# A change to a kernel

A Trainium2 kernel in raw Bass. Each change is traced through the code before it is run; then its result is given, and at the end why.

## The inputs

The reference program's inputs, by name, type and shape:

~~~text
L0_attn_x: float32 [1, 1024, 512]
L0_attn_wq_a: float32 [128, 512]
L0_attn_q_a_ln_w: float32 [128]
L0_attn_wq_b: float32 [4096, 128]
L0_attn_wkv_a: float32 [96, 512]
L0_attn_kv_a_ln_w: float32 [32]
L0_attn_wkv_b: float32 [6144, 32]
L0_attn_wo: float32 [512, 4096]
L0_ffn_gate_w: int32 [1376, 512]
L0_ffn_gate_s: float32 [1]
L0_ffn_up_w: int32 [1376, 512]
L0_ffn_up_s: float32 [1]
L0_ffn_down_w: int32 [512, 1376]
L0_ffn_down_s: float32 [1]
L0_c: float32 [1, 512]
L0_wmod: float32 [512, 3072]
~~~

## The kernel

This version passes the check below. Parts that the changes do not touch are left out, as marked.

~~~python
import concourse.bass as bass
from concourse import mybir
from concourse.alu_op_type import AluOpType as ALU
from contextlib import ExitStack
import math
import numpy as np
F32 = mybir.dt.float32
F32R = mybir.dt.float32r
BF16 = mybir.dt.bfloat16
I32 = mybir.dt.int32
ACT = mybir.ActivationFunctionType
AX = mybir.AxisListType
P = 128
S, D, H = 1024, 512, 32
R, L, HALF = 128, 32, 32
NOPE, VD = 64, 128
I = 1376
G, HG = 8, 4
KR = 2 * HALF + L
KD = D // P
NS = S // P
QB = 512
NQB = S // QB
# ... lines 24 to 27 left out
MASKED = -1e30
STEPS = [(qb, kt) for qb in range(NQB) for kt in range((qb + 1) * QB // P)]
# ... lines 30 to 36 stand in the diff
def maxima_parts():
    parts = []
    for qt in range(NS):
        for lo in range(0, (qt + 1) * P, 512):
# ... lines 41 to 47 stand in the diff
    return (NOPE + 2 * HALF) ** -0.5 * m * m
def width(s):
    qb, kt = STEPS[s]
    return min(QB, (qb + 1) * QB - kt * P)
def units_of(s):
    return width(s) // P
def first_tile(s):
    return (STEPS[s][0] + 1) * QB // P - units_of(s)
EXPS = [(s, i, min(2, units_of(s) - i)) for s in range(NSTEP) for i in range(0, units_of(s), 2)]
NEXP = len(EXPS)
# ... lines 58 to 63 stand in the diff
    def __init__(self, sem):
        self.c, self.small, self.rope, self.tables, self.wa = (
            sem("c_loaded"), sem("small_loaded"), sem("rope_loaded"), sem("tables_loaded"), sem("wa_loaded"))
        self.x = [sem("x_half0"), sem("x_half1")]
        self.wm = [sem(f"wmod{n}_loaded") for n in range(6)]
        self.w, self.xr, self.wv = sem("weights_loaded"), sem("x_reloaded"), sem("wv_loaded")
        self.wo = [sem("wo_even_loaded"), sem("wo_odd_loaded")]
        self.const, self.one, self.silu, self.scb = sem("constants"), sem("bias_row"), sem("silu_c"), sem("scb")
        self.m, self.mc = sem("mod_products"), sem("mod_copied")
        self.mv, self.sq, self.rs, self.xn = sem("moments"), sem("roots"), sem("rstd"), sem("x_normal")
        self.wah, self.wal = sem("wa_high"), sem("wa_low")
        self.tr, self.full, self.hi, self.lo = sem("h_turned"), sem("h_full"), sem("h_high"), sem("h_low")
        self.pj, self.ss, self.rt, self.inv = sem("projected"), sem("squares"), sem("rms_roots"), sem("rms_inverse")
# ... lines 77 to 89 stand in the diff
            sem("attn_high"), sem("attn_low"), sem("products"), sem("products_gated"), sem("residual"))
        self.mv2, self.sq2, self.rs2, self.xn2 = sem("moments2"), sem("roots2"), sem("rstd2"), sem("x_normal2")
        self.tr2, self.full2, self.hi2, self.lo2 = sem("h2_turned"), sem("h2_full"), sem("h2_high"), sem("h2_low")
        self.fw = [sem("ffn_even_loaded"), sem("ffn_odd_loaded")]
        self.fh, self.fl, self.fdh, self.fdl = sem("ffn_high"), sem("ffn_low"), sem("down_high"), sem("down_low")
        self.fg, self.fu, self.fsg, self.fhid = sem("gate"), sem("up"), sem("silu_gate"), sem("hidden")
        self.hh, self.hl = sem("hidden_high"), sem("hidden_low")
        self.y2, self.yr2, self.ot = sem("down"), sem("down_gated"), sem("out_tile")
        self.st = [sem("stored_even"), sem("stored_odd")]
class Memory:
    def __init__(self, nc):
# ... lines 101 to 108 stand in the diff
        self.cT = take("cT", [P, KD])
        self.silu_c = take("silu_c", [P, KD])
        self.ffn_s = take("ffn_s", [P, 3])
        self.mod_col = take("mod_col", [P, 4, KD])
        self.eps = take("eps", [P, 2])
# ... lines 114 to 120 stand in the diff
        rest = self.at
        self.KH = take("KH", [P, S], F32R)
        self.KL = take("KL", [P, S], F32R)
        self.V = take("V", [P, NS, L])
# ... lines 125 to 127 left out
        self.sin = take("sin", [P, S])
        self.cos = take("cos", [P, S])
        big = self.at
        self.PR = take("PR", [P, 3, HG, QB])
        self.RD = take("RD", [P, QB])
        self.inverse = take("inverse", [P, QB // L])
        self.RT = take("RT", [P, 4, 512])
        self.RE = take("RE", [P, 2, 512])
        self.WP = take("WP", [P, 2 * P])
        self.WN = take("WN", [NOPE, HG, R])
        self.WK = take("WK", [NOPE, HG, L])
# ... lines 139 to 149 stand in the diff
        self.WAL = take("WAL", [P, KD, ROWS], F32R)
        self.xn = take("xn", [P, 2, D])
# ... lines 152 to 161 left out
        self.key = take("key", [P, 2, KR])
        assert self.at <= rest
        self.at = late
        self.WI = take("WI", [P, 2, 2, KD, P], I32)
        self.DI = take("DI", [P, 2, D], I32)
        self.at = big
# ... lines 168 to 172 left out
        self.at = big
        self.DH = take("DH", [P, NCH, D], F32R)
        self.DL = take("DL", [P, NCH, D], F32R)
        self.at = rest
        self.Y2 = take("Y2", [P, 2, D])
        self.OT = take("OT", [P, 2, D])
# ... lines 179 to 193 stand in the diff
        self.HH, self.HL = [[self.hidden_part(hl, b) for b in range(2)] for hl in range(2)]
    def take(self, name, shape, dt=F32):
        size = 2 if dt == BF16 else 4
        for n in shape[1:]:
            size *= n
        offset = self.at
        self.at += (size + 31) // 32 * 32
# ... lines 201 to 207 stand in the diff
        return self.key[:, b].rearrange("p (n c) -> p c n", c=3)
    def slot(self, s):
        qb, kt = STEPS[s]
# ... lines 211 to 226 stand in the diff
        places += [(0.06 + 0.1 * m, ("fold", m), 1.3) for m in range(G)]
        places += [(0.3 + 0.3 * n, ("gate", n), 2.5) for n in range(2)]
    else:
        places += maxima_places()
# ... lines 231 to 261 stand in the diff
    places += [(place + 0.15, (name[0], name[1], "next"), 0) for place, name, _ in QUERY_PLACES]
    places += [(0.1 + 0.35 * n + 0.08 * k, ("modrow", n, k), 0) for n in range(2) for k in range(KD)]
    return [name for _, name, _ in sorted(places, key=lambda x: x[0])]
TABLES = [window_table(w) for w in range(G)]
PROLOGUE = prologue_table()
BANKED = ("w", "even", "odd", "lat", "part", "rows", "den", "fold")
def side_turns():
    order = [(name[0], 0) + name[1:] for _, name, _ in QUERY_PLACES]
# ... lines 270 to 280 stand in the diff
    kind = name[0]
    g = w + 2 if kind in ("w", "even", "odd", "lat", "split") else w + 1 if kind in ("part", "join", "rows") else w
    if kind in ("den", "inv", "norm") and name[1] == 1:
        g = w - 1
    return (kind, g) + name[1:]
TURN = side_turns()
DEN0 = {w: TURN[("den", w, 0)] for w in range(G)}
# ... lines 288 to 295 stand in the diff
        sp.dma_start(M.PR[:, n % 3], t["wmod"][MOD_ORDER[n]]).then_inc(S_.wm[n], 16)
    def load_weights(g):
        if g > 0:
            sp.wait_ge(S_.wl, g)
# ... lines 300 to 315 stand in the diff
            sp.wait_ge(S_.side, TURN[("fold", G - 1, m - 2)] + 1)
        sp.dma_start(M.WO[m % 2], t["wo"][m].rearrange("p (h d) -> p h d", h=HG)).then_inc(S_.wo[m % 2], 16)
# ... lines 318 to 325 left out
    for dst, name in ((M.lnq, "lnq"), (M.lnkv, "lnkv"), (M.ffn_s, "ffn_s")):
        sp.dma_start(dst[:], t[name]).then_inc(S_.small, 16)
    sp.dma_start(M.rope_k[:], t["rope_k"]).then_inc(S_.rope, 16)
    for n in (2, 3, 4):
        load_mod(n)
    sp.dma_start(M.cos[:], t["cos"]).then_inc(S_.tables, 16)
# ... lines 332 to 353 stand in the diff
    load_chunk(1)
    for ch in range(2, NCH):
        sp.wait_ge(S_.fl, ch - 1)
        sp.wait_ge(S_.fdl, ch - 1)
# ... lines 358 to 364 left out
def pe_program(nc, M, PS, S_):
# ... lines 366 to 378 left out
        ins = pe.matmul(PS[:, 3 + n, :], M.scb[:, k, :], M.PR[:, (4 + n) % 3, k, :], start=(k == 0), stop=(k == KD - 1))
# ... lines 380 to 389 left out
    def project_inputs(st):
# ... lines 391 to 396 left out
        for n, (h, w) in enumerate(((M.hH, M.WAH), (M.hL, M.WAH), (M.hH, M.WAL))):
            for k in range(KD):
                ins = pe.matmul(PS[:, 2 + b, 0:ROWS], h[:, b, k, :], w[:, k, :], start=(n == 0 and k == 0),
                                stop=(n == 2 and k == KD - 1))
        ins.then_inc(S_.pj, 1)
    def turn_latents(st):
# ... lines 403 to 405 left out
            pe.wait_ge(S_.ql, st - 1)
        pe.transpose(PS[:, 4 + b, 0:P], M.qn[:, b, :], M.ident[:])
# ... lines 408 to 414 stand in the diff
        pe.wait_ge(S_.w, 48 * (g + 1))
        for h in ((0, 1), (2,), (3,))[i]:
            ins = pe.matmul(bank[:, h * L:(h + 1) * L], M.WN[:, h, :], M.WK[:, h, :], start=True, stop=True)
        ins.then_inc(S_.side, 1)
    def project_queries(kind, g, hf):
        block = ("even", "odd", "lat").index(kind)
        cols = slice(hf * 512, hf * 512 + 512)
        bank = side_bank(TURN[(kind, g, hf)])
        pe.wait_ge(S_.wl, g + 1)
        for k, (w, q) in enumerate(((M.WH, M.QNH), (M.WL, M.QNH), (M.WH, M.QNL))):
            ins = pe.matmul(bank, w[:, block * P:(block + 1) * P], q[:, cols], start=(k == 0), stop=(k == 2))
        ins.then_inc(S_.side, 1)
    def maxima_part(g, k):
# ... lines 428 to 436 stand in the diff
            ins = pe.matmul(corner, M.identb[:], M.maskb[:].unsqueeze(1).broadcast_to([P, n, P]), start=False, stop=True)
        ins.then_inc(S_.side, 1)
# ... lines 439 to 451 stand in the diff
        pe.wait_ge(S_.wv, 16)
        pe.wait_ge(S_.wo[m % 2], 16 * (m // 2 + 1))
        for h in range(HG):
            ins = pe.matmul(bank[h * L:(h + 1) * L, :], M.WV[:, m, h, :], M.WO[m % 2][:, h, :], start=True, stop=True)
        ins.then_inc(S_.side, 1)
    def side(key):
        kind, g = key[0:2]
        if kind == "w":
            fold_nope(g, key[2])
        elif kind in ("even", "odd", "lat"):
            project_queries(kind, g, key[2])
        elif kind == "part":
            maxima_part(g, key[2])
        elif kind == "rows":
            maxima_rows(g)
        elif kind == "den":
            denominator(g, key[2])
        elif kind == "fold":
            fold_values(key[2])
    def scores(w, s, i):
        qb, kt = STEPS[s]
        e = FIRST_EXP[s] + i // 2
        turn = NEXP * w + e
        if i % 2 == 0 and turn >= 2:
            pe.wait_ge(S_.p, turn - 1)
# ... lines 477 to 490 stand in the diff
        qb, kt = STEPS[s]
        wd = width(s)
        pe.wait_ge(S_.p, NEXP * w + LAST_EXP[s] + 1)
        if kt == 0 and 2 * w + qb > 0:
            pe.wait_ge(S_.o, 2 * w + qb)
        for h in range(HG):
            ins = pe.matmul(PS[h * L:(h + 1) * L, 4, QB - wd:QB], M.V[:, kt, :], M.slot(s)[:, h, 0:wd],
                            start=(kt == 0), stop=(kt == blocks_of(qb) - 1))
        ins.then_inc(S_.pv, 1)
# ... lines 500 to 504 left out
    for st in range(NS + 3):
        if st < NS:
            turn_inputs(st)
        if 0 <= st - 1 < NS:
# ... lines 509 to 515 stand in the diff
    columns = [(n, d) for n in (2, 3) for d in range(KD)]
    for _, name, _ in QUERY_PLACES:
# ... lines 518 to 523 left out
    for name in PROLOGUE:
        if name[0] == "modrow":
            mod_rows(name[1], name[2])
        else:
# ... lines 528 to 548 stand in the diff
        pe.wait_ge(S_.al, st + 1)
        if st >= 2:
            pe.wait_ge(S_.yr, st - 1)
        for n, (a, w) in enumerate(((M.AH, M.MH), (M.AL, M.MH), (M.AH, M.ML))):
            for g in range(G):
                ins = pe.matmul(PS[:, b, :], a[:, b, g, :], w[:, g, :], start=(n == 0 and g == 0), stop=(n == 2 and g == G - 1))
        ins.then_inc(S_.y, 1)
    def turn_hidden(st):
        b = st % 2
        pe.wait_ge(S_.xn2, st + 1)
        if st >= 2:
            pe.wait_ge(S_.full2, st - 1)
# ... lines 561 to 567 stand in the diff
            turn_hidden(st - 1)
    def gate_up(ch):
# ... lines 570 to 573 left out
        for w, hf in ((0, 0), (1, 0), (0, 1), (1, 1)) if ch == 0 else ((0, 0), (0, 1), (1, 0), (1, 1)):
            if ch == 0 and w == 0:
                pe.wait_ge(S_.lo2, NS // 2 * (hf + 1))
            for n, (a, h) in enumerate(((M.FH, M.h2H), (M.FL, M.h2H), (M.FH, M.h2L))):
                for k in range(KD):
                    ins = pe.matmul(PS[0:m, 4 * b + 2 * w + hf, :], a[:, b, w, k, 0:m],
# ... lines 580 to 603 left out
def act_program(nc, t, M, PS, S_):
    act = nc.scalar
    xt = t["x"].rearrange("(n p) d -> p n d", p=P)
    for hf in range(2):
# ... lines 608 to 613 left out
    for hf in range(2):
# ... lines 615 to 631 left out
        bank = PS[:, 2 + b, :]
# ... lines 633 to 640 left out
    def latents_high(st):
        b = st % 2
        cols = slice(st * P, (st + 1) * P)
        bank = PS[:, 4 + b, :]
# ... lines 645 to 647 left out
    for st in range(NS + 3):
# ... lines 649 to 651 left out
            roots(st - 2)
        if 0 <= st - 3 < NS:
# ... lines 654 to 666 stand in the diff
        if key[0] == "w" and key[2] == 2:
            weights_high(key[1])
        elif key[0] == "split":
            split_high(key[1], key[2])
    def exponentials(w, e):
        s, i, n = EXPS[e]
        qb, kt = STEPS[s]
        turn = NEXP * w + e
        act.wait_ge(S_.sc, turn + 1)
        if i == 0 and kt == 0:
            if w > 0:
                act.wait_ge(S_.side, (DEN0, DEN1)[qb][w - 1] + 1)
        elif i == 0:
            j = ADDS.index(s)
            before = NSTEP * w + ADDS[j - 2] - (NSTEP if j < 2 else 0)
# ... lines 682 to 688 stand in the diff
    def empty(w, qb):
        act.wait_ge(S_.pv, NSTEP * w + (4 if qb == 0 else NSTEP))
        act.activation(M.out_of(w, qb), PS[:, 4, :], ACT.Copy).then_inc(S_.o, 1)
    for _, name, _ in QUERY_PLACES:
        side((name[0], 0) + name[1:])
    for name in PROLOGUE:
        if name[-1] == "next":
# ... lines 696 to 720 stand in the diff
            act.wait_ge(S_.y, st - 1)
        act.activation(M.AH[:, st % 2], M.attn[:, :, st * P:(st + 1) * P], ACT.Copy).then_inc(S_.ah, 1)
# ... lines 723 to 726 left out
    def modulate2(st):
# ... lines 728 to 731 left out
        for d in range(KD):
            ins = act.activation(M.full2[:, b, d, :], PS[:, 2 + b, d * P:(d + 1) * P], ACT.Identity,
                                 scale=M.mod_col[:, 2, d:d + 1], bias=M.mod_col[:, 3, d:d + 1])
# ... lines 735 to 741 stand in the diff
            attn_high(st + 1)
        if st > 0:
# ... lines 744 to 793 left out
def dve_program(nc, M, PS, S_):
    dve = nc.vector
    n_mv = 0
    for hf in range(2):
# ... lines 798 to 804 left out
        dve.reciprocal(M.rstd[:, half], M.rstd[:, half]).then_inc(S_.rs, 1)
    dve.wait_ge(S_.small, 48)
# ... lines 807 to 813 stand in the diff
        dve.wait_ge(S_.m, n + 1)
        dve.tensor_scalar(M.mod_col[:, n, :], dst, 1.0 if n % 2 == 0 else 0.0, None, ALU.add).then_inc(S_.mc, 1)
# ... lines 816 to 836 left out
        bank = PS[:, 2 + b, :]
# ... lines 838 to 853 left out
        cols = slice(st * P, (st + 1) * P)
        bank = PS[:, 4 + b, :]
# ... lines 856 to 869 left out
    def weights_folded(g, i):
        turn = TURN[("w", g, i)]
        h0, h1 = ((0, 2), (2, 3), (3, 4))[i]
        if i == 0:
            dve.wait_ge(S_.w, 48 * (g + 1))
            if g > 0:
                dve.wait_ge(S_.wl, g)
# ... lines 877 to 883 stand in the diff
        half = 2 * g + hf
        dve.wait_ge(S_.side, turn + 1)
# ... lines 886 to 900 stand in the diff
            dve.tensor_tensor(M.RE[:, 1, :], M.RT[:, 2, :], M.RT[:, 3, :], ALU.add).then_inc(S_.re, 1)
# ... lines 902 to 946 stand in the diff
                      M.inverse[:].unsqueeze(2).broadcast_to([P, QB // L, L])).then_inc(S_.rd, 1)
    def fold_copied(m):
        turn = TURN[("fold", G - 1, m)]
        dve.wait_ge(S_.side, turn + 1)
        if m == 0:
            dve.wait_ge(S_.sc, NEXP * (G - 1))
# ... lines 953 to 959 stand in the diff
        dve.scalar_tensor_tensor(out=size, in0=gate[:], scalar=-1.0, in1=gate[:], op0=ALU.mult, op1=ALU.max).then_inc(S_.gt, 1)
        dve.tensor_scalar(twice, gate[:], 0.0, 2.0, ALU.is_ge, ALU.mult).then_inc(S_.gt, 1)
# ... lines 962 to 966 left out
    def side(key):
        kind, g = key[0:2]
        if kind == "w":
            weights_folded(g, key[2])
        elif kind == "even":
            even(g, key[2])
        elif kind == "odd":
            odd(g, key[2])
        elif kind == "lat":
            latent(g, key[2])
        elif kind == "split" and g == 0:
            split_low_first(key[2])
        elif kind == "part":
            part_reduced(g, key[2])
        elif kind == "join":
            join(g)
        elif kind == "rows":
            rows_copied(g)
        elif kind == "den":
            sums_copied(g, key[2])
        elif kind == "inv":
            invert(g, key[2])
        elif kind == "fold":
            fold_copied(key[2])
        elif kind == "gate":
            floor_gate(key[2])
    def add(w, s):
        qb, kt = STEPS[s]
        wd = width(s)
        j = ADDS.index(s)
        dve.wait_ge(S_.p, NEXP * w + LAST_EXP[s] + 1)
# ... lines 998 to 1006 stand in the diff
        side((name[0], 0) + name[1:])
        if len(columns) > 4:
            n, d = columns.pop(0)
# ... lines 1010 to 1012 left out
    for name in PROLOGUE:
        if name[0] == "modrow":
            if name[2] == KD - 1:
                gate_copied(name[1])
# ... lines 1017 to 1037 stand in the diff
                          ALU.subtract).then_inc(S_.al, 1)
    def gated(st):
# ... lines 1040 to 1124 left out
def pool_program(nc, M, S_):
# ... lines 1126 to 1142 left out
    pool.memset(M.identb[:], 0.0).then_inc(S_.mask, 1)
    pool.memset(M.maskb[:], 0.0).then_inc(S_.mask, 1)
    pool.wait_ge(S_.mask, 2)
    pool.affine_select(out=M.identb[:], in_=M.identb[:], compare_op=ALU.not_equal, fill=1.0, base=0,
# ... lines 1147 to 1164 stand in the diff
    def normalise(w, qb):
        pool.wait_ge(S_.o, 2 * w + qb + 1)
        pool.wait_ge(S_.rd, 2 * (2 * w + qb + 1))
        pool.tensor_tensor(M.out_of(w, qb), M.out_of(w, qb), M.RD[:], ALU.mult).then_inc(S_.no, 1)
    def side(key):
        kind, g = key[0:2]
        if kind == "w" and key[2] == 2:
            weights_low(g)
        elif kind == "odd" and g > 0:
            rotate(g, key[2])
        elif kind == "split" and g > 0:
# ... lines 1176 to 1213 stand in the diff
        pool.wait_ge(S_.yr, st + 1)
        pool.tensor_tensor(M.x1[:, st, :], M.x1[:, st, :], M.Y[:, st % 2], ALU.add).then_inc(S_.yg, 1)
        if st > 0:
            pool.wait_ge(S_.hi2, st)
            cols = slice((st - 1) * P, st * P)
# ... lines 1219 to 1221 left out
    cols = slice((NS - 1) * P, NS * P)
# ... lines 1223 to 1230 left out
def build(nc, t, out):
    with ExitStack() as top:
        S_ = Signals(lambda name: top.enter_context(nc.semaphore(name)))
        PS = top.enter_context(nc.psum_tensor("PS", [P, 8, 512], F32))
        M = Memory(nc)
# ... lines 1236 to 1248 left out
    keep = 1.0 - ramp
    extra = 1.0 / base ** (np.arange(0, dim, 2, dtype=np.float32) / dim)
    inv = extra / factor * (1.0 - keep) + extra * keep
# ... lines 1252 to 1272 left out
        "cos": np.tile(cosT, (4, 1)),
        "sin": np.tile(sinT, (4, 1)),
# ... lines 1275 to 1295 left out
~~~

## The check

Each version is built for the chip and then run in the instruction-level simulator with its race detector on. The run must end, and the outputs must be finite and agree with the reference within bounds. A version can fail by a data race, a semaphore race, a deadlock, NaN or inf, wrong values, a read of memory that it has not written, or a refusal by the build. The simulator fills memory that was never written with NaN and refuses most reads of bytes that still belong to an earlier tile. The race detector takes semaphore waits and drains, with what follows from them, as order. Queue order serves between TensorE's matmuls and transposes, except in the row-tile case below; on another engine it does not order a compute instruction's write after an earlier compute instruction's read, whatever the distance. It also counts as data races, when nothing orders them, two engines on one PSUM bank and 32-partition quadrant, reads included; two matmuls from different row tiles of one tiling mode into one bank and quadrant; and two Pool instructions in which different Q7 cores both read or both write the same 16 partitions, the cores being counted from each operand's start partition. A wait on an engine's compute instruction covers its earlier compute instructions. Most reads of SBUF or PSUM bytes last written under another tensor's name are refused, padding included.

## Change 1, to the kernel above

~~~diff
--- before.py
+++ after.py
@@ -30,7 +30,6 @@
 NSTEP = len(STEPS)
 ADDS = [s for s in range(NSTEP) if STEPS[s][1] > 0]
 NADD = len(ADDS)
-POOL_HEADS = 2
 ROWS = R + KR + 2 * HALF
 KV = R + 2 * HALF
 MOD_ORDER = [1, 0, 4, 3, 2, 5]
@@ -41,7 +40,7 @@
             w = min(512, (qt + 1) * P - lo)
             n = 512 // w
             parts += [(qt, lo, w, h, n) for h in range(0, HG, n)]
-    return sorted(parts, key=lambda part: part[3] + part[4])
+    return sorted(parts, key=lambda part: (part[0] >= NS // 2, part[3] + part[4]))
 PARTS = maxima_parts()
 def softmax_scale():
     m = 0.1 * math.log(128.0) + 1.0
@@ -58,6 +57,15 @@
 FIRST_EXP = [min(e for e in range(NEXP) if EXPS[e][0] == s) for s in range(NSTEP)]
 LAST_EXP = [max(e for e in range(NEXP) if EXPS[e][0] == s) for s in range(NSTEP)]
 DIAGONALS = [s for s in range(NSTEP) if first_tile(s) == STEPS[s][1]]
+UNITS = [(s, i) for s in range(NSTEP) for i in range(units_of(s))]
+NUNIT = len(UNITS)
+VALUE_LAG, ADD_LAG = 3, 2
+def due(n, lag):
+    return [((n - lag) // NUNIT * -1, s) for s in range(NSTEP) if UNITS.index((s, units_of(s) - 1)) == (n - lag) % NUNIT]
+VALUES = [due(n, VALUE_LAG) for n in range(NUNIT)]
+SUMS = [due(n, ADD_LAG) for n in range(NUNIT)]
+LATE_VALUES = [s for n in range(NUNIT) for ago, s in VALUES[n] if ago]
+LATE_SUMS = [s for n in range(NUNIT) for ago, s in SUMS[n] if ago]
 def blocks_of(qb):
     return (qb + 1) * QB // P
 class Signals:
@@ -77,13 +85,13 @@
         self.cr, self.kr, self.t2 = sem("latents_read"), sem("key_made"), sem("latents_turned")
         self.qh, self.ql = sem("latents_high"), sem("latents_low")
         self.wf, self.wh, self.wl = sem("w_folded"), sem("w_high"), sem("w_low")
-        self.side, self.free = sem("side_filled"), sem("side_free")
+        self.side, self.free = sem("side_filled"), [sem(f"side_bank{b}_free") for b in range(3)]
         self.re, self.th, self.lh, self.tl = sem("rotated"), sem("rot_high"), sem("latent_high"), sem("rot_low")
-        self.q = [sem(f"q_sent{h}") for h in range(HG)]
+        self.q = [[sem(f"q_half{hf}_sent{h}") for h in range(HG)] for hf in range(2)]
         self.nm, self.nd = sem("maxima_joined"), sem("maxima_sent")
         self.mask = sem("masks")
         self.sc, self.p, self.pv = sem("scores"), sem("weights"), sem("values")
-        self.ad, self.ae = sem("pool_added"), sem("dve_added")
+        self.ad = sem("added")
         self.o, self.rd, self.no = sem("values_copied"), sem("sums_inverted"), sem("values_normal")
         self.mh, self.gt = sem("fold_high"), sem("gate_floor")
         self.ah, self.al, self.y, self.yr, self.yg = (
@@ -101,8 +109,9 @@
         self.nc = nc
         self.at = 16512
         take = self.take
+        self.identr = nc.alloc_sbuf_tensor_at("identr", [P, P], F32R, offset=self.at)
         self.ident = take("ident", [P, P])
-        self.ones = take("ones", [P, P])
+        self.ones = take("ones", [P, L])
         self.gate_a = take("gate_a", [P, D])
         self.gate_b = take("gate_b", [P, D])
         self.lnq = take("lnq", [P, 1])
@@ -114,7 +123,7 @@
         self.stats = take("stats", [P, NS, 6])
         self.mv = take("mv", [P, NS, 2])
         self.rstd = take("rstd", [P, NS])
-        self.Q = take("Q", [P, 2, 2, HG, S], F32R)
+        self.Q = take("Q", [P, 2, 2, NQB, HG, QB], F32R)
         self.TQ = take("TQ", [P, 3, 2, S], F32R)
         wide = self.at
         self.wide = take("wide", [P, NC, S])
@@ -139,11 +148,12 @@
         self.WF = take("WF", [P, 3 * P])
         self.WH = take("WH", [P, 3 * P], F32R)
         self.WL = take("WL", [P, 3 * P], F32R)
-        self.NMa = take("NMa", [P, HG, NS])
+        self.NMa = take("NMa", [P, 2, HG, NS // 2])
         self.NMb = take("NMb", [P, HG, NS // 2])
         self.NM = take("NM", [HG * NS, P], F32R)
         self.identb = take("identb", [P, P], BF16)
         self.maskb = take("maskb", [P, P], BF16)
+        self.mask = take("mask", [P, P], F32R)
         self.at = wide
         self.WA = take("WA", [P, KD, ROWS])
         self.WAH = take("WAH", [P, KD, ROWS], F32R)
@@ -179,15 +189,16 @@
         assert self.at <= late
         self.x1 = self.TQ[:, 0:2].bitcast(F32).rearrange("p b l (n d) -> p (b l n) d", d=D)
         self.wo_slot = self.TQ[:, 2].bitcast(F32)
-        self.MH = self.Q[:, 0, 0].rearrange("p h (n d) -> p (h n) d", d=D)
-        self.ML = self.Q[:, 0, 1].rearrange("p h (n d) -> p (h n) d", d=D)
-        self.h2H, self.h2L = self.Q[:, 1, 0], self.Q[:, 1, 1]
+        self.MH = self.Q[:, 0, 0].rearrange("p f h q -> p (f h) q")
+        self.ML = self.Q[:, 0, 1].rearrange("p f h q -> p (f h) q")
+        self.h2H, self.h2L = [self.Q[:, 1, hl].rearrange("p f h q -> p (f h q)").rearrange("p (k s) -> p k s", s=S)
+                              for hl in range(2)]
         self.attn = self.wide[:, 0:G, :]
         self.SUM = [self.wide[:, G:G + 2, :].rearrange("p c (h q) -> p (c h) q", q=QB), self.PR[:, 2]]
         self.scb = self.RD[:].rearrange("p (k n) -> p k n", k=KD)
         self.WO = [self.RT[:], self.wo_slot.rearrange("p l (n d) -> p (l n) d", d=D)]
         self.WV = self.RE[:].rearrange("p a (g h l) -> p (a g) h l", h=HG, l=L)
-        self.FH, self.FL = [self.Q[:, 0, hl].rearrange("p h s -> p (h s)")
+        self.FH, self.FL = [self.Q[:, 0, hl].rearrange("p f h q -> p (f h q)")
                             .rearrange("p (b w k m) -> p b w k m", b=2, w=2, k=KD) for hl in range(2)]
         self.SG = self.wo_slot[:, 0, :]
         self.hid_rest = self.wo_slot[:, 1, :]
@@ -201,7 +212,7 @@
         assert self.at <= 229344, name
         return self.nc.alloc_sbuf_tensor_at(name, shape, dt, offset=offset)
     def hidden_part(self, hl, b):
-        whole = self.Q[:, b, hl].rearrange("p h s -> p (h s)")
+        whole = self.Q[:, b, hl].rearrange("p f h q -> p (f h q)")
         lo = whole.shape[1] // 2 if b == 0 else 0
         return whole[:, lo:lo + NCH * P].rearrange("p (c n) -> p c n", n=P)
     def key_parts(self, b):
@@ -211,16 +222,16 @@
         return self.SUM[qb] if kt == 0 else self.PR[:, ADDS.index(s) % 2]
     def out_of(self, g, qb):
         return self.attn[:, g, qb * QB:(qb + 1) * QB]
-QUERY_PLACES = [(0.13, ("w", 0), 0.5), (0.14, ("w", 1), 0.15), (0.15, ("w", 2), 0.15), (0.25, ("even", 0), 1.2),
-                (0.28, ("odd", 0), 1.2), (0.36, ("lat", 0), 1.3), (0.40, ("split", 0), 0.0),
-                (0.54, ("even", 1), 1.2), (0.57, ("odd", 1), 1.2), (0.65, ("lat", 1), 1.3), (0.75, ("split", 1), 0.0)]
-WINDOW_US = 56.0
+QUERY_PLACES = [(0.10, ("w", 0), 0.5), (0.105, ("w", 1), 0.15), (0.11, ("w", 2), 0.15), (0.26, ("even", 0), 1.2),
+                (0.29, ("odd", 0), 1.2), (0.34, ("lat", 0), 1.3), (0.38, ("split", 0), 0.0),
+                (0.47, ("even", 1), 1.2), (0.50, ("odd", 1), 1.2), (0.55, ("lat", 1), 1.3), (0.60, ("split", 1), 0.0)]
+WINDOW_US = 57.0
 SLACK = 0.04
 def maxima_places():
     cost = [0.14 + w * n / 960 for _, _, w, _, n in PARTS]
-    begin, end = 0.1, 0.80
+    begin, end = 0.04, 0.78
     places = [(begin + (end - begin) * sum(cost[:k]) / sum(cost), ("part", k), cost[k]) for k in range(len(PARTS))]
-    return places + [(end + 0.01, ("join",), 0.1), (end + 0.02, ("rows",), 0.3)]
+    return places + [(end + 0.02, ("join",), 0.1), (end + 0.07, ("rows",), 0.3)]
 def window_table(w):
     places = []
     if w == G - 1:
@@ -231,31 +242,22 @@
         if w < G - 2:
             places += QUERY_PLACES
     if w > 0:
-        places += [(0.09, ("den", 1), 0.7), (0.10, ("inv", 1), 0.8), (0.17, ("norm", 1), 0.0)]
-    total = sum(width(s) for s in range(NSTEP))
-    table = {}
-    place = free = 0.0
-    for s in range(NSTEP + 1):
-        spots = [(("s", s, i), 3 * P / 4, None) for i in range(units_of(s))] if s < NSTEP else []
-        if s > 0:
-            if s == NSTEP:
-                spots.append(("last", 0, 1))
-            spots.append((("v", s - 1), width(s - 1) / 8, None))
-        if s == NSTEP:
-            spots.append(("end", 0, 0))
-        for spot, cost, keep in spots:
-            if spot[0] == "v" and s - 1 in ADDS:
-                free = max(free, place) + ((HG - POOL_HEADS) * width(s - 1) / 850 + 0.07) / WINDOW_US
-            place += cost / total
-            places.sort(key=lambda x: x[0])
-            names = table.setdefault(spot, [])
-            while places and (len(places) > keep if keep is not None else max(places[0][0], free - SLACK) <= place):
-                _, name, busy = places.pop(0)
-                names.append(name)
-                free = max(free, place) + busy / WINDOW_US
-        if s == 4:
-            places.append((place + 0.04, ("den", 0), 0.7))
-            places += [(place + 0.05, ("inv", 0), 0.8), (place + 0.12, ("norm", 0), 0.0)]
+        places += [(0.15, ("den", 1), 0.7), (0.16, ("inv", 1), 0.8), (0.24, ("norm", 1), 0.0)]
+    places += [(0.42, ("den", 0), 0.7), (0.43, ("inv", 0), 0.8), (0.50, ("norm", 0), 0.0)]
+    places.sort(key=lambda x: x[0])
+    table = []
+    free = 0.0
+    for n in range(NUNIT):
+        place = (n + 1) / NUNIT
+        for ago, s in SUMS[n]:
+            if s in ADDS:
+                free = max(free, place) + (HG * width(s) / 960 + 0.07) / WINDOW_US
+        names = []
+        while places and (n == NUNIT - 1 or max(places[0][0], free - SLACK) <= place):
+            _, name, busy = places.pop(0)
+            names.append(name)
+            free = max(free, place) + busy / WINDOW_US
+        table.append(names)
     return table
 def prologue_table():
     places = [(place, name, 0) for place, name, _ in maxima_places()]
@@ -270,11 +272,8 @@
     for name in PROLOGUE:
         order.append((name[0], 1, name[1]) if name[-1] == "next" else (name[0], 0) + name[1:])
     for w in range(G):
-        for s in range(NSTEP + 1):
-            units = [("s", s, i) for i in range(units_of(s))] if s < NSTEP else ["last"]
-            for spot in units + [("v", s - 1)]:
-                order += [of_window(w, name) for name in TABLES[w].get(spot, [])]
-        order += [of_window(w, name) for name in TABLES[w]["end"]]
+        for names in TABLES[w]:
+            order += [of_window(w, name) for name in names]
     order.append(("den", G - 1, 1))
     return {key: n for n, key in enumerate(key for key in order if key[0] in BANKED)}
 def of_window(w, name):
@@ -288,8 +287,12 @@
 DEN1 = {w: TURN[("den", w, 1)] for w in range(G)}
 def bank_of(turn):
     return 5 + turn % 3
+def freed(key):
+    return TURN[key] // 3 + 1
 def sp_program(nc, t, out, M, S_):
     sp = nc.sync
+    def wait_free(engine, key):
+        engine.wait_ge(S_.free[TURN[key] % 3], freed(key))
     def load_mod(n):
         if n >= 3:
             sp.wait_ge(S_.m, n - 2)
@@ -300,16 +303,17 @@
         sp.dma_start(M.WP[:], t["wq_pe"][g]).then_inc(S_.w, 16)
         sp.dma_start(M.WN[:].rearrange("p h r -> p (h r)"), t["wq_nope"][g]).then_inc(S_.w, 16)
         sp.dma_start(M.WK[:].rearrange("p h r -> p (h r)"), t["wk"][g]).then_inc(S_.w, 16)
-    def send_queries(g):
-        sp.wait_ge(S_.tl, 2 * (g + 1))
+    def send_queries(g, hf):
+        cols = slice(hf * QB, hf * QB + QB)
+        sp.wait_ge(S_.tl, 2 * g + hf + 1)
         if g > 1:
-            sp.wait_ge(S_.sc, NEXP * (g - 1))
+            sp.wait_ge(S_.sc, NEXP * (g - 2) + (FIRST_EXP[4] if hf == 0 else NEXP))
         for h in range(HG):
-            sp.dma_start(M.Q[0:KR, g % 2, :, h, :].bitcast(F32),
-                         M.TQ[h * L:(h + 1) * L].bitcast(F32)).then_inc(S_.q[h], 16)
+            sp.dma_start(M.Q[0:KR, g % 2, :, hf, h, :].bitcast(F32),
+                         M.TQ[h * L:(h + 1) * L, :, :, cols].bitcast(F32)).then_inc(S_.q[hf][h], 16)
     def send_maxima(g):
-        sp.wait_ge(S_.free, TURN[("rows", g)] + 1)
-        sp.dma_start(M.Q[KR:KR + 1, g % 2, 0, :, :].rearrange("p h (n q) -> p (h n) q", q=P).bitcast(F32),
+        wait_free(sp, ("rows", g))
+        sp.dma_start(M.Q[KR:KR + 1, g % 2, 0].rearrange("p f h (n q) -> p (f h n) q", q=P).bitcast(F32),
                      M.NM[:].bitcast(F32)).then_inc(S_.nd, 16)
     def load_wo(m):
         if m >= 2:
@@ -332,22 +336,29 @@
     sp.dma_start(M.sin[:], t["sin"]).then_inc(S_.tables, 16)
     load_weights(0)
     sp.wait_ge(S_.one, 1)
-    send_queries(0)
+    send_queries(0, 0)
+    send_queries(0, 1)
     load_weights(1)
     load_mod(5)
+    send_queries(1, 0)
     send_maxima(0)
-    for w in range(G - 1):
+    for w in range(G):
         if w < G - 2:
             load_weights(w + 2)
-        send_queries(w + 1)
+        if w < G - 1:
+            send_queries(w + 1, 1)
+        if w < G - 2:
+            send_queries(w + 2, 0)
         if w == G - 2:
-            for h in range(HG):
-                sp.wait_ge(S_.q[h], 16 * G)
+            for hf in range(2):
+                for h in range(HG):
+                    sp.wait_ge(S_.q[hf][h], 16 * G)
             sp.dma_start(M.x1, t["x"].rearrange("(n p) d -> p n d", p=P)).then_inc(S_.xr, 16)
             sp.dma_start(M.RE[:].rearrange("p a b -> p (a b)"), t["wv"]).then_inc(S_.wv, 16)
             load_wo(0)
             load_wo(1)
-        send_maxima(w + 1)
+        if w < G - 1:
+            send_maxima(w + 1)
     for m in range(2, G):
         load_wo(m)
     load_chunk(0)
@@ -408,7 +419,7 @@
         pe.transpose(PS[0:KR, 4 + b, P:2 * P], M.key[:, b, :], M.ident[:]).then_inc(S_.t2, 1)
     def side_bank(turn):
         if turn >= 3:
-            pe.wait_ge(S_.free, turn - 2)
+            pe.wait_ge(S_.free[turn % 3], turn // 3)
         return PS[:, bank_of(turn), :]
     def fold_nope(g, i):
         bank = side_bank(TURN[("w", g, i)])
@@ -428,9 +439,10 @@
         qt, lo, w, h0, n = PARTS[k]
         bank = side_bank(TURN[("part", g, k)])
         diagonal = (qt + 1) * P == lo + w
+        qs = slice(qt % 4 * P, qt % 4 * P + P)
         for i in range(n):
-            pe.wait_ge(S_.q[h0 + i], 16 * (g + 1))
-            ins = pe.matmul(bank[:, i * w:(i + 1) * w], M.Q[0:KR, g % 2, 0, h0 + i, qt * P:(qt + 1) * P],
+            pe.wait_ge(S_.q[qt // 4][h0 + i], 16 * (g + 1))
+            ins = pe.matmul(bank[:, i * w:(i + 1) * w], M.Q[0:KR, g % 2, 0, qt // 4, h0 + i, qs],
                             M.KH[0:KR, lo:lo + w], start=(i == 0), stop=(i == n - 1 and not diagonal))
         if diagonal:
             corner = bank[:, 0:n * w].rearrange("p (h k) -> p h k", k=w)[:, :, w - P:]
@@ -439,13 +451,12 @@
     def maxima_rows(g):
         bank = side_bank(TURN[("rows", g)])
         pe.wait_ge(S_.nm, g + 1)
-        pe.transpose(bank[0:HG * NS, 0:P], M.NMa[:].rearrange("p h n -> p (h n)"), M.ident[:]).then_inc(S_.side, 1)
+        pe.transpose(bank[0:HG * NS, 0:P], M.NMa[:].rearrange("p f h n -> p (f h n)"), M.ident[:]).then_inc(S_.side, 1)
     def denominator(w, qb):
         bank = side_bank((DEN0, DEN1)[qb][w])
         pe.wait_ge(S_.ad, NADD * w + (3 if qb == 0 else NADD))
-        pe.wait_ge(S_.ae, NADD * w + (3 if qb == 0 else NADD))
         for h in range(HG):
-            ins = pe.matmul(bank[h * L:(h + 1) * L, :], M.ones[:, 0:L], M.SUM[qb][:, h, :], start=True, stop=True)
+            ins = pe.matmul(bank[h * L:(h + 1) * L, :], M.ones[:], M.SUM[qb][:, h, :], start=True, stop=True)
         ins.then_inc(S_.side, 1)
     def fold_values(m):
         bank = side_bank(TURN[("fold", G - 1, m)])
@@ -477,14 +488,15 @@
         if s == 0 and i == 0:
             pe.wait_ge(S_.nd, 16 * (w + 1))
         ks = slice(kt * P, (kt + 1) * P)
-        qs = slice((first_tile(s) + i) * P, (first_tile(s) + i + 1) * P)
+        q0 = (first_tile(s) + i) * P - qb * QB
+        qs = slice(q0, q0 + P)
         dst = PS[:, 2 * (turn % 2) + i % 2, :]
-        pe.matmul(dst, M.KH[0:KR + 1, ks], M.Q[0:KR + 1, w % 2, 0, :, qs], start=True, stop=False)
-        pe.matmul(dst, M.KL[0:KR, ks], M.Q[0:KR, w % 2, 0, :, qs], start=False, stop=False)
         diagonal = i == 0 and s in DIAGONALS
-        ins = pe.matmul(dst, M.KH[0:KR, ks], M.Q[0:KR, w % 2, 1, :, qs], start=False, stop=not diagonal)
+        pe.matmul(dst, M.KH[0:KR + 1, ks], M.Q[0:KR + 1, w % 2, 0, qb, :, qs], start=True, stop=False)
+        pe.matmul(dst, M.KL[0:KR, ks], M.Q[0:KR, w % 2, 0, qb, :, qs], start=False, stop=False)
+        ins = pe.matmul(dst, M.KH[0:KR, ks], M.Q[0:KR, w % 2, 1, qb, :, qs], start=False, stop=not diagonal)
         if diagonal:
-            ins = pe.matmul(dst, M.maskb[:], M.identb[:].unsqueeze(1).broadcast_to([P, HG, P]), start=False, stop=True)
+            ins = pe.matmul(dst, M.mask[:], M.identr[:].unsqueeze(1).broadcast_to([P, HG, P]), start=False, stop=True)
         if i + 1 == EXPS[e][1] + EXPS[e][2]:
             ins.then_inc(S_.sc, 1)
     def values(w, s):
@@ -509,7 +521,7 @@
             project_inputs(st - 1)
         if 0 <= st - 3 < NS:
             turn_latents(st - 3)
-    pe.wait_ge(S_.mask, 4)
+    pe.wait_ge(S_.mask, 5)
     pe.wait_ge(S_.one, 1)
     pe.wait_ge(S_.ql, NS)
     pe.wait_ge(S_.scb, 1)
@@ -528,21 +540,15 @@
             side((name[0], 1, name[1]) if name[-1] == "next" else (name[0], 0) + name[1:])
     pe.wait_ge(S_.mc, 6)
     for w in range(G):
-        for s in range(NSTEP + 1):
-            if s < NSTEP:
-                for i in range(units_of(s)):
-                    scores(w, s, i)
-                    for name in TABLES[w].get(("s", s, i), []):
-                        side(of_window(w, name))
-            if s == NSTEP:
-                for name in TABLES[w]["last"]:
-                    side(of_window(w, name))
-            if s > 0:
-                values(w, s - 1)
-                for name in TABLES[w].get(("v", s - 1), []):
-                    side(of_window(w, name))
-        for name in TABLES[w]["end"]:
-            side(of_window(w, name))
+        for n, (s, i) in enumerate(UNITS):
+            scores(w, s, i)
+            for ago, before in VALUES[n]:
+                if ago <= w:
+                    values(w - ago, before)
+            for name in TABLES[w][n]:
+                side(of_window(w, name))
+    for s in LATE_VALUES:
+        values(G - 1, s)
     denominator(G - 1, 1)
     def products(st):
         b = st % 2
@@ -561,7 +567,8 @@
         for d in range(KD):
             ins = pe.transpose(PS[:, 2 + b, d * P:(d + 1) * P], M.xn2[:, b, d * P:(d + 1) * P], M.ident[:])
         ins.then_inc(S_.tr2, 1)
-    pe.wait_ge(S_.free, len(TURN))
+    for b in range(3):
+        pe.wait_ge(S_.free[b], (len(TURN) + 2 - b) // 3)
     for st in range(NS):
         products(st)
         if st > 0:
@@ -654,13 +661,14 @@
             latents_high(st - 3)
     def weights_high(g):
         act.wait_ge(S_.wf, g + 1)
-        act.wait_ge(S_.free, TURN[("w", g, 2)] + 1)
+        for i in range(3):
+            act.wait_ge(S_.free[TURN[("w", g, i)] % 3], freed(("w", g, i)))
         act.activation(M.WH[:], M.WF[:], ACT.Copy).then_inc(S_.wh, 1)
     def split_high(g, hf):
         cols = slice(hf * 512, hf * 512 + 512)
-        if hf == 0 and g > 0:
+        if g > 0:
             for h in range(HG):
-                act.wait_ge(S_.q[h], 16 * g)
+                act.wait_ge(S_.q[hf][h], 16 * g)
         act.wait_ge(S_.re, 2 * (2 * g + hf) + 2)
         act.activation(M.TQ[:, 0:2, 0, cols], M.RE[:], ACT.Copy).then_inc(S_.th, 1)
     def side(key):
@@ -682,7 +690,6 @@
             if before > 0:
                 act.wait_ge(S_.pv, before + 1)
                 act.wait_ge(S_.ad, NADD * w + j - 1)
-                act.wait_ge(S_.ae, NADD * w + j - 1)
         banks = PS[:, 2 * (turn % 2):2 * (turn % 2) + n, :].rearrange("p u (h q) -> p u h q", q=P)
         tiles = M.slot(s)[:, :, i * P:(i + n) * P].rearrange("p h (u q) -> p u h q", q=P)
         act.activation(tiles, banks, ACT.Exp).then_inc(S_.p, 1)
@@ -696,25 +703,16 @@
             side((name[0], 1, name[1]))
     act.wait_ge(S_.mc, 6)
     for w in range(G):
-        for s in range(NSTEP + 1):
-            if s < NSTEP:
-                for i in range(units_of(s)):
-                    e = FIRST_EXP[s] + i // 2
-                    if i + 1 == EXPS[e][1] + EXPS[e][2]:
-                        exponentials(w, e)
-                    for name in TABLES[w].get(("s", s, i), []):
-                        side(of_window(w, name))
-            if s == NSTEP:
-                for name in TABLES[w]["last"]:
-                    side(of_window(w, name))
-            if s > 0:
-                for name in TABLES[w].get(("v", s - 1), []):
-                    side(of_window(w, name))
-            if s == 4:
-                empty(w, 0)
-        for name in TABLES[w]["end"]:
-            side(of_window(w, name))
-        empty(w, 1)
+        for n, (s, i) in enumerate(UNITS):
+            e = FIRST_EXP[s] + i // 2
+            if i + 1 == EXPS[e][1] + EXPS[e][2]:
+                exponentials(w, e)
+            for ago, before in VALUES[n]:
+                if ago <= w and before in (3, NSTEP - 1):
+                    empty(w - ago, STEPS[before][0])
+            for name in TABLES[w][n]:
+                side(of_window(w, name))
+    empty(G - 1, 1)
     def attn_high(st):
         act.wait_ge(S_.no, 2 * (G - 1) + st * P // QB + 1)
         if st >= 2:
@@ -735,7 +733,6 @@
         ins.then_inc(S_.full2, 1)
     act.wait_ge(S_.pv, NSTEP * G)
     act.wait_ge(S_.ad, NADD * G)
-    act.wait_ge(S_.ae, NADD * G)
     attn_high(0)
     for st in range(NS):
         if st < NS - 1:
@@ -807,7 +804,8 @@
     dve.wait_ge(S_.const, 5)
     dve.wait_ge(S_.silu, 1)
     for k in range(KD):
-        ins = dve.tensor_scalar(M.scb[:, k, :], M.ones[:], M.silu_c[:, k:k + 1], None, ALU.mult)
+        ins = dve.tensor_scalar(M.scb[:, k, :].rearrange("p (n l) -> p n l", l=L),
+                                M.ones[:].unsqueeze(1).broadcast_to([P, P // L, L]), M.silu_c[:, k:k + 1], None, ALU.mult)
     ins.then_inc(S_.scb, 1)
     dve.tensor_scalar(M.lnq[:], M.lnq[:], softmax_scale(), None, ALU.mult)
     def mod_copied(n, dst):
@@ -877,7 +875,7 @@
             dve.tensor_scalar(M.WF[:, 0:2 * P], M.WP[:], M.lnq[:], None, ALU.mult).then_inc(S_.wf, 1)
         dve.wait_ge(S_.side, turn + 1)
         dve.tensor_scalar(M.WF[:, 2 * P + h0 * L:2 * P + h1 * L], PS[:, bank_of(turn), h0 * L:h1 * L], M.lnq[:], None,
-                          ALU.mult).then_inc(S_.free, 1)
+                          ALU.mult).then_inc(S_.free[turn % 3], 1)
     def even(g, hf):
         turn = TURN[("even", g, hf)]
         cols = slice(hf * 512, hf * 512 + 512)
@@ -886,15 +884,15 @@
         if half > 0:
             dve.wait_ge(S_.re, 2 * half)
         dve.tensor_tensor(M.RT[:, 0, :], PS[:, bank_of(turn), :], M.cos[:, cols], ALU.mult)
-        dve.tensor_tensor(M.RT[:, 3, :], PS[:, bank_of(turn), :], M.sin[:, cols], ALU.mult).then_inc(S_.free, 1)
+        dve.tensor_tensor(M.RT[:, 3, :], PS[:, bank_of(turn), :], M.sin[:, cols], ALU.mult).then_inc(S_.free[turn % 3], 1)
     def odd(g, hf):
         turn = TURN[("odd", g, hf)]
         cols = slice(hf * 512, hf * 512 + 512)
         dve.wait_ge(S_.side, turn + 1)
         dve.tensor_tensor(M.RT[:, 1, :], PS[:, bank_of(turn), :], M.sin[:, cols], ALU.mult)
-        dve.tensor_tensor(M.RT[:, 2, :], PS[:, bank_of(turn), :], M.cos[:, cols], ALU.mult).then_inc(S_.free, 1)
+        dve.tensor_tensor(M.RT[:, 2, :], PS[:, bank_of(turn), :], M.cos[:, cols], ALU.mult).then_inc(S_.free[turn % 3], 1)
         if g == 0:
-            dve.wait_ge(S_.free, turn + 1)
+            dve.wait_ge(S_.free[turn % 3], freed(("odd", g, hf)))
             if hf == 1:
                 dve.wait_ge(S_.tl, 1)
             dve.tensor_tensor(M.RE[:, 0, :], M.RT[:, 0, :], M.RT[:, 1, :], ALU.subtract).then_inc(S_.re, 1)
@@ -902,45 +900,46 @@
     def latent(g, hf):
         turn = TURN[("lat", g, hf)]
         cols = slice(hf * 512, hf * 512 + 512)
-        if hf == 0 and g > 0:
+        if g > 0:
             for h in range(HG):
-                dve.wait_ge(S_.q[h], 16 * g)
+                dve.wait_ge(S_.q[hf][h], 16 * g)
         dve.wait_ge(S_.side, turn + 1)
         dve.tensor_copy(M.TQ[:, 2, 0, cols], PS[:, bank_of(turn), :]).then_inc(S_.lh, 1)
         dve.wait_ge(S_.lh, 2 * g + hf + 1)
         dve.tensor_tensor(M.TQ[:, 2, 1, cols], PS[:, bank_of(turn), :], M.TQ[:, 2, 0, cols].bitcast(F32),
-                          ALU.subtract).then_inc(S_.free, 1)
+                          ALU.subtract).then_inc(S_.free[turn % 3], 1)
     def split_low_first(hf):
         cols = slice(hf * 512, hf * 512 + 512)
-        dve.wait_ge(S_.free, TURN[("lat", 0, hf)] + 1)
+        dve.wait_ge(S_.free[TURN[("lat", 0, hf)] % 3], freed(("lat", 0, hf)))
         dve.wait_ge(S_.th, hf + 1)
         dve.tensor_tensor(M.TQ[:, 0:2, 1, cols], M.RE[:], M.TQ[:, 0:2, 0, cols].bitcast(F32),
                           ALU.subtract).then_inc(S_.tl, 1)
     def part_reduced(g, k):
         qt, lo, w, h0, n = PARTS[k]
         turn = TURN[("part", g, k)]
-        dst = M.NMb[:, h0:h0 + n, qt - NS // 2] if lo > 0 else M.NMa[:, h0:h0 + n, qt]
+        dst = M.NMb[:, h0:h0 + n, qt % 4] if lo > 0 else M.NMa[:, qt // 4, h0:h0 + n, qt % 4]
         dve.wait_ge(S_.side, turn + 1)
         dve.tensor_reduce(dst, PS[:, bank_of(turn), 0:n * w].rearrange("p (h k) -> p h k", k=w), axis=AX.X, op=ALU.max,
-                          negate=True).then_inc(S_.free, 1)
+                          negate=True).then_inc(S_.free[turn % 3], 1)
     def join(g):
-        dve.wait_ge(S_.free, TURN[("part", g, len(PARTS) - 1)] + 1)
-        dve.tensor_tensor(M.NMa[:, :, NS // 2:], M.NMa[:, :, NS // 2:], M.NMb[:], ALU.min).then_inc(S_.nm, 1)
+        for k in (len(PARTS) - 3, len(PARTS) - 2, len(PARTS) - 1):
+            dve.wait_ge(S_.free[TURN[("part", g, k)] % 3], freed(("part", g, k)))
+        dve.tensor_tensor(M.NMa[:, 1], M.NMa[:, 1], M.NMb[:], ALU.min).then_inc(S_.nm, 1)
     def rows_copied(g):
         turn = TURN[("rows", g)]
         dve.wait_ge(S_.side, turn + 1)
         if g > 0:
             dve.wait_ge(S_.nd, 16 * g)
-        dve.tensor_copy(M.NM[:], PS[0:HG * NS, bank_of(turn), 0:P]).then_inc(S_.free, 1)
+        dve.tensor_copy(M.NM[:], PS[0:HG * NS, bank_of(turn), 0:P]).then_inc(S_.free[turn % 3], 1)
     def sums_copied(w, qb):
         turn = (DEN0, DEN1)[qb][w]
         dve.wait_ge(S_.side, turn + 1)
         if 2 * w + qb > 0:
             dve.wait_ge(S_.no, 2 * w + qb)
-        dve.transpose(M.RD[:], PS[:, bank_of(turn), :]).then_inc(S_.free, 1)
+        dve.transpose(M.RD[:], PS[:, bank_of(turn), :]).then_inc(S_.free[turn % 3], 1)
     def invert(w, qb):
         half = 2 * w + qb
-        dve.wait_ge(S_.free, (DEN0, DEN1)[qb][w] + 1)
+        dve.wait_ge(S_.free[(DEN0, DEN1)[qb][w] % 3], freed(("den", w, qb)))
         dve.reciprocal(M.inverse[:], M.RD[:].rearrange("p (n l) -> p n l", l=L)[:, :, 0]).then_inc(S_.rd, 1)
         dve.wait_ge(S_.rd, 2 * half + 1)
         dve.transpose(M.RD[:].rearrange("p (n l) -> p n l", l=L),
@@ -953,7 +952,7 @@
         dve.tensor_copy(M.MH[:, m, :], PS[:, bank_of(turn), :]).then_inc(S_.mh, 1)
         dve.wait_ge(S_.mh, m + 1)
         dve.tensor_tensor(M.ML[:, m, :], PS[:, bank_of(turn), :], M.MH[:, m, :].bitcast(F32),
-                          ALU.subtract).then_inc(S_.free, 1)
+                          ALU.subtract).then_inc(S_.free[turn % 3], 1)
     def floor_gate(n):
         gate = (M.gate_a, M.gate_b)[n]
         size, twice = M.cos[:, 0:D], M.cos[:, D:2 * D]
@@ -998,9 +997,9 @@
         if kt == 1:
             dve.wait_ge(S_.pv, NSTEP * w + s)
         if NADD * w + j > 0:
-            dve.wait_ge(S_.ae, NADD * w + j)
-        sums = M.SUM[qb][:, POOL_HEADS:, QB - wd:QB]
-        dve.tensor_tensor(sums, sums, M.slot(s)[:, POOL_HEADS:, 0:wd], ALU.add).then_inc(S_.ae, 1)
+            dve.wait_ge(S_.ad, NADD * w + j)
+        sums = M.SUM[qb][:, :, QB - wd:QB]
+        dve.tensor_tensor(sums, sums, M.slot(s)[:, :, 0:wd], ALU.add).then_inc(S_.ad, 1)
     dve.wait_ge(S_.tables, 32)
     columns = [(n, d) for n in (2, 3) for d in range(KD)]
     for _, name, _ in QUERY_PLACES:
@@ -1017,21 +1016,14 @@
         else:
             side((name[0], 1, name[1]) if name[-1] == "next" else (name[0], 0) + name[1:])
     for w in range(G):
-        for s in range(NSTEP + 1):
-            if s < NSTEP:
-                for i in range(units_of(s)):
-                    for name in TABLES[w].get(("s", s, i), []):
-                        side(of_window(w, name))
-            if s == NSTEP:
-                for name in TABLES[w]["last"]:
-                    side(of_window(w, name))
-            if s > 0:
-                if s - 1 in ADDS:
-                    add(w, s - 1)
-                for name in TABLES[w].get(("v", s - 1), []):
-                    side(of_window(w, name))
-        for name in TABLES[w]["end"]:
-            side(of_window(w, name))
+        for n in range(NUNIT):
+            for ago, s in SUMS[n]:
+                if ago <= w and s in ADDS:
+                    add(w - ago, s)
+            for name in TABLES[w][n]:
+                side(of_window(w, name))
+    for s in LATE_SUMS:
+        add(G - 1, s)
     def attn_low(st):
         dve.wait_ge(S_.ah, st + 1)
         dve.tensor_tensor(M.AL[:, st % 2], M.attn[:, :, st * P:(st + 1) * P], M.AH[:, st % 2].bitcast(F32),
@@ -1147,18 +1139,21 @@
                        pattern=[[-1, P]], channel_multiplier=1).then_inc(S_.mask, 1)
     pool.affine_select(out=M.maskb[:], in_=M.maskb[:], compare_op=ALU.is_ge, fill=MASKED, base=0,
                        pattern=[[-1, P]], channel_multiplier=1).then_inc(S_.mask, 1)
+    pool.wait_ge(S_.mask, 4)
+    pool.tensor_copy(M.mask[:], M.maskb[:]).then_inc(S_.mask, 1)
     def weights_low(g):
         pool.wait_ge(S_.wh, g + 1)
         pool.tensor_tensor(M.WL[:], M.WF[:], M.WH[:].bitcast(F32), ALU.subtract).then_inc(S_.wl, 1)
     def rotate(g, hf):
         half = 2 * g + hf
-        pool.wait_ge(S_.free, TURN[("odd", g, hf)] + 1)
+        for kind in ("even", "odd"):
+            pool.wait_ge(S_.free[TURN[(kind, g, hf)] % 3], freed((kind, g, hf)))
         pool.wait_ge(S_.tl, half)
         pool.tensor_tensor(M.RE[:, 0, :], M.RT[:, 0, :], M.RT[:, 1, :], ALU.subtract).then_inc(S_.re, 1)
         pool.tensor_tensor(M.RE[:, 1, :], M.RT[:, 2, :], M.RT[:, 3, :], ALU.add).then_inc(S_.re, 1)
     def split_low(g, hf):
         cols = slice(hf * 512, hf * 512 + 512)
-        pool.wait_ge(S_.free, TURN[("lat", g, hf)] + 1)
+        pool.wait_ge(S_.free[TURN[("lat", g, hf)] % 3], freed(("lat", g, hf)))
         pool.wait_ge(S_.th, 2 * g + hf + 1)
         pool.tensor_tensor(M.TQ[:, 0:2, 1, cols], M.RE[:], M.TQ[:, 0:2, 0, cols].bitcast(F32),
                            ALU.subtract).then_inc(S_.tl, 1)
@@ -1176,38 +1171,15 @@
             split_low(g, key[2])
         elif kind == "norm":
             normalise(g, key[2])
-    def add(w, s):
-        qb, kt = STEPS[s]
-        wd = width(s)
-        j = ADDS.index(s)
-        pool.wait_ge(S_.p, NEXP * w + LAST_EXP[s] + 1)
-        if kt == 1:
-            pool.wait_ge(S_.pv, NSTEP * w + s)
-        if NADD * w + j > 0:
-            pool.wait_ge(S_.ad, NADD * w + j)
-        sums = M.SUM[qb][:, 0:POOL_HEADS, QB - wd:QB]
-        pool.tensor_tensor(sums, sums, M.slot(s)[:, 0:POOL_HEADS, 0:wd], ALU.add).then_inc(S_.ad, 1)
     for _, name, _ in QUERY_PLACES:
         side((name[0], 0) + name[1:])
     for name in PROLOGUE:
         if name[-1] == "next":
             side((name[0], 1, name[1]))
     for w in range(G):
-        for s in range(NSTEP + 1):
-            if s < NSTEP:
-                for i in range(units_of(s)):
-                    for name in TABLES[w].get(("s", s, i), []):
-                        side(of_window(w, name))
-            if s == NSTEP:
-                for name in TABLES[w]["last"]:
-                    side(of_window(w, name))
-            if s > 0:
-                if s - 1 in ADDS:
-                    add(w, s - 1)
-                for name in TABLES[w].get(("v", s - 1), []):
-                    side(of_window(w, name))
-        for name in TABLES[w]["end"]:
-            side(of_window(w, name))
+        for n in range(NUNIT):
+            for name in TABLES[w][n]:
+                side(of_window(w, name))
     normalise(G - 1, 1)
     pool.wait_ge(S_.xr, 16)
     for st in range(NS):
~~~

### Trace

1. The hunks in order.
- `POOL_HEADS` removed; `PARTS` sorted with query tiles 0 to 3 first.
- New `UNITS`, `due`, `VALUES`, `SUMS`, `LATE_VALUES`, `LATE_SUMS`.
- `free` becomes three semaphores, `q` becomes 2 × 4, `ae` removed.
- `identr` (F32R) allocated at the offset of `ident`; `ones` shrinks to [P, 32].
- `Q` becomes [P, 2, 2, NQB, HG, QB]; `NMa` reshaped; new `mask` (F32R); views `MH`, `ML`, `h2H`, `h2L`, `FH`, `FL`, `hidden_part` adapted.
- `QUERY_PLACES`, `maxima_places`, `window_table`, `side_turns` rescheduled; `freed` added.
- SP: `send_queries(g, hf)`, `send_maxima`, new issue order.
- PE: `side_bank`, `maxima_part`, `maxima_rows`, `denominator`; the diagonal matmul in `scores` reads `M.mask` and `M.identr`; `mask` wait 5; lagged main loop; final `free` waits.
- ACT: `weights_high`, `split_high`, `ae` waits removed, lagged loop.
- DVE: `scb` from broadcast `ones`; increments on `free[turn % 3]`; `add` covers all heads on `ad`; lagged loop.
- Pool: copy into `mask`; `free` waits; `add` removed.

2. Lag arithmetic. `STEPS` has 4 + 8 = 12 steps. Widths are 512, 384, 256, 128 for qb 0, and 512 five times then 384, 256, 128 for qb 1. Units: 4, 3, 2, 1, 4, 4, 4, 4, 4, 3, 2, 1, so NUNIT = 36. Last units: 3, 6, 8, 9, 13, 17, 21, 25, 29, 32, 34, 35. Values fall at last + 3: s10 at n = 1 and s11 at n = 2 of the next window (ago = 1), so `LATE_VALUES` = [10, 11]. Sums fall at last + 2: s10 at n = 0, s11 at n = 1, `LATE_SUMS` = [10, 11]. Both are in `ADDS`, so `ADDS.index(s)` in the tail `add` succeeds. NADD = 10, NEXP = 20.

3. Slot reuse against lagged values. `ADDS` = [1,2,3,5,...,11], slot `PR[:, j % 2]`. Does the first exponential of step s wait for values that PE issues too late? It waits `pv >= before + 1` for the step two ADDS back.
- s = 3: scores at n = 9, needs values(1), issued at n = 9 directly after them. values(1) needs `p` of step 1 only. Closed.
- s = 5: exponential at n = 15, needs values(2) at n = 11.
- s = 11: n = 35, needs values(9), 32 + 3 = 35, after the scores of n = 35.
- s = 1 of window w: n = 5, needs values(w−1, 10) at n = 1.
The `ad` wait for s = 3 is j − 1 = 1, add(1) at n = 8. None of these forms a cycle.

4. kt == 0 exponentials. Step 0, exponential at n = 1, waits for `DEN0[w-1]`, placed at 0.42 of the previous window. Step 4, exponential at n = 11, waits for `DEN1[w-1]`, placed at 0.15, that is n = 5 at the earliest. Could `free - SLACK` delay it past the point where PE stalls? PE waits `p >= turn - 1` for that exponential at n = 14. DVE load up to there: adds of about 1.1, 0.6, 1.7, 1.1, 0.6 µs plus parts of about 0.67 µs and 0.8 for weights, roughly 0.15 of the window by place 0.15. The denominator lands near n = 5 to 7, ahead of n = 14. It needs `ad >= 10w`, given by add(w−1, 11) at n = 1.

5. PSUM bank 4. values(w, 0) at n = 6 waits `o >= 2w`; ACT issues empty(w−1, 1) at n = 2 after `pv >= 12w`, met by values(w−1, 11) at n = 2. values(w, 4) at n = 16 waits `o >= 2w + 1`; empty(w, 0) is at n = 12. `add` with kt == 1 waits `pv >= 12w + s`: add(1) at n = 8 needs values(0) at n = 6, add(5) at n = 19 needs values(4) at n = 16. Each producer precedes its waiter.

6. `free` counts. Turn t increments `free[t % 3]` to t // 3 + 1 = `freed`. `side_bank` waits `turn // 3`, the value left by turn − 3 on the same bank. Final waits: bank b has ⌈(len − b)/3⌉ = (len + 2 − b) // 3 turns, which matches. All increments come from DVE, so each count has one meaning.

7. Query sends. `send_queries(g, hf)` waits `tl >= 2g + hf + 1`. For hf = 0 it overwrites buffer g % 2, half 0, read by scores of window g − 2 in steps 0 to 3; `FIRST_EXP[4]` = 2 + 2 + 1 + 1 = 6 covers these. Rows 0:96 are written here, row 96 by `send_maxima`, which waits on the rows turn of group g, late in window g − 1, after window g − 2 on PE. `split_high` and `latent` wait `q[hf][h] >= 16g` before rewriting the `TQ` half. SP order: send(w+1, 1) needs `sc >= 20w`, the end of window w − 1, and qt ≥ 4 parts are sorted later. `load_weights(w+2)` waits `wl >= w + 2`, from the previous window. No cycle appears. The `NMa` order (f h n) equals the destination order (f h n).

8. The removed Pool `add` takes its waits on `p`, `pv`, `ad` with it. Pool's `normalise` has its own `o` and `rd` waits. `ad` now has DVE as its only incrementer, 10 per window, as `ae` had.

9. `mask`. Pool waits `mask >= 4`, copies `maskb` into `mask`, raises 5; PE waits 5. Both operands start at partition 0 in SBUF, legal for GpSimd. It is written under its own name before the first read. Growth is 512 bytes against 384 saved on `ones`.

10. `identr`. `nc.alloc_sbuf_tensor_at("identr", [P, P], F32R, offset=self.at)` does not advance `self.at`, so `ident = take("ident", ...)` occupies the same 512 bytes per partition at offset 16512. Who writes those bytes under the name `identr`? The name is new, so the lines left out, which belong to the passing version, cannot refer to it. In the diff it appears only at allocation and in the read `M.identr[:].unsqueeze(1).broadcast_to([P, HG, P])`. The passing version reads `M.ident[:]` in its transposes, so these bytes are written under `ident`. Elsewhere the same data is read as both F32 and F32R through `.bitcast` on one tensor; this one is a second tensor. The first read is `scores(0, 0, 0)`: first_tile(0) = 4 − 4 = 0 = kt, so step 0 is in `DIAGONALS` and i == 0. The check refuses most reads of bytes last written under another tensor's name. This read happens on every schedule.

11. Build risks ahead of that. The new matmul has two F32R operands, output 128 × 512 fp32, one bank. Whether the builder refuses two overlapping allocations or a broadcast F32R moving operand, the Trainium skill does not say; no printed line shows a refusal. The `ones` writer is among the lines left out.

12. Weighing. Steps 2 to 9 show consistent counts and no certain race or cycle in the prologue. Step 10 gives a fault that is certain, met at the first scores unit of window 0, before any lagged schedule of the windows is exercised. The forecast is a refused read of `identr`, whose bytes were last written as `ident`.

Verdict before the run: it reads memory that it has not written, or goes out of bounds (chance of passing: 7 in 100).

### Result

The version read memory that it had not written, or went out of bounds.

~~~text
RuntimeError: Attempt to read data for sbuf tensor identr_49 (id: 6) accessed memory that's potentially conflicting with
  - ident_50 (line 213, 
~~~

## Why change 1 failed

Another version passed the same check. Against the failing version:

~~~diff
--- before.py
+++ after.py
@@ -109,7 +109,6 @@
         self.nc = nc
         self.at = 16512
         take = self.take
-        self.identr = nc.alloc_sbuf_tensor_at("identr", [P, P], F32R, offset=self.at)
         self.ident = take("ident", [P, P])
         self.ones = take("ones", [P, L])
         self.gate_a = take("gate_a", [P, D])
@@ -120,6 +119,10 @@
         self.ffn_s = take("ffn_s", [P, 3])
         self.mod_col = take("mod_col", [P, 4, KD])
         self.eps = take("eps", [P, 2])
+        moments = self.at
+        self.NMa = take("NMa", [P, 2, HG, NS // 2])
+        self.NMb = take("NMb", [P, HG, NS // 2])
+        self.at = moments
         self.stats = take("stats", [P, NS, 6])
         self.mv = take("mv", [P, NS, 2])
         self.rstd = take("rstd", [P, NS])
@@ -148,12 +151,11 @@
         self.WF = take("WF", [P, 3 * P])
         self.WH = take("WH", [P, 3 * P], F32R)
         self.WL = take("WL", [P, 3 * P], F32R)
-        self.NMa = take("NMa", [P, 2, HG, NS // 2])
-        self.NMb = take("NMb", [P, HG, NS // 2])
         self.NM = take("NM", [HG * NS, P], F32R)
         self.identb = take("identb", [P, P], BF16)
         self.maskb = take("maskb", [P, P], BF16)
         self.mask = take("mask", [P, P], F32R)
+        self.identr = take("identr", [P, P], F32R)
         self.at = wide
         self.WA = take("WA", [P, KD, ROWS])
         self.WAH = take("WAH", [P, KD, ROWS], F32R)
@@ -521,7 +523,7 @@
             project_inputs(st - 1)
         if 0 <= st - 3 < NS:
             turn_latents(st - 3)
-    pe.wait_ge(S_.mask, 5)
+    pe.wait_ge(S_.mask, 6)
     pe.wait_ge(S_.one, 1)
     pe.wait_ge(S_.ql, NS)
     pe.wait_ge(S_.scb, 1)
@@ -1141,6 +1143,7 @@
                        pattern=[[-1, P]], channel_multiplier=1).then_inc(S_.mask, 1)
     pool.wait_ge(S_.mask, 4)
     pool.tensor_copy(M.mask[:], M.maskb[:]).then_inc(S_.mask, 1)
+    pool.tensor_copy(M.identr[:], M.ident[:]).then_inc(S_.mask, 1)
     def weights_low(g):
         pool.wait_ge(S_.wh, g + 1)
         pool.tensor_tensor(M.WL[:], M.WF[:], M.WH[:].bitcast(F32), ALU.subtract).then_inc(S_.wl, 1)
~~~

The change allocates `identr` with `nc.alloc_sbuf_tensor_at("identr", [P, P], F32R, offset=self.at)` without advancing `self.at`. So `take("ident", [P, P])` lands on the same 128 × 4 = 512 bytes per partition at offset 16512. No printed line writes `identr`. The message names the pair: a read of `identr_49` conflicting with `ident_50`. The only printed read is the diagonal matmul in `scores`, `M.identr[:].unsqueeze(1).broadcast_to([P, HG, P])`. It is first reached at step 0, unit 0, where first_tile(0) = 4 − 4 = 0 = kt. The deciding rule is the check's own: most reads of bytes last written under another tensor's name are refused, and this one was. The passing kernel read `M.identb` there, which Pool fills under its own name.

The repair removes the aliased allocation and gives `identr` its own bytes with `take("identr", [P, P], F32R)`. It fills them with `pool.tensor_copy(M.identr[:], M.ident[:]).then_inc(S_.mask, 1)`. It raises PE's wait to `pe.wait_ge(S_.mask, 6)`, which counts two memsets, two `affine_select` and two copies. It also moves `NMa` and `NMb` (128 + 64 = 192 bytes) onto the bytes of `stats`; those lines do not touch `identr`, and `part_reduced` writes both tensors under their own names before `join` reads them. This is a cure: the tensor is written under its name and ordered before the read. On a chip the shared bytes would hold the identity, so likely no harm (not run).

The trace in hindsight. Step 10 decided it: it found that `identr` shares the 512 bytes of `ident`, has no writer under its own name, and is read at `scores(0, 0, 0)`. The message names exactly that pair.

Step 10 rested partly on left-out lines, since the writer of `ident` is not printed; the message confirms the conflict. Step 4 rested on an estimate of DVE load for the place of `("den", 1)`. The result settles the doubt of step 11: the build accepted the overlapping allocation and the broadcast F32R operand. The other version passes in the simulator with the schedule of steps 2 to 8 untouched.

To carry over. When a change allocates a second tensor at the offset of an existing one to get another dtype, find the instruction that writes it under the new name before its first read, and the semaphore count that orders that write. If none exists, the check refuses most such reads even though the bytes hold the intended values.
